# A change to a kernel

A Trainium2 kernel in Tile for eight cores. Each change is traced through the code before it is run; then its result is given, and at the end why.

## The inputs

From the reference program:

~~~python
kernel_name = 'mk_decoder_postln_d1_seqx_r4_a7bde1'
~~~

The reference program's inputs, by name, type and shape, before any split over the cores:

~~~text
x: bfloat16 [16, 100, 256]
ctx_1024: bfloat16 [16, 361, 256]
L0_attn_Wq: bfloat16 [256, 256]
L0_attn_bq: bfloat16 [256]
L0_attn_Wk: bfloat16 [256, 256]
L0_attn_bk: bfloat16 [256]
L0_attn_Wv: bfloat16 [256, 256]
L0_attn_bv: bfloat16 [256]
L0_attn_Wo: bfloat16 [256, 256]
L0_attn_bo: bfloat16 [256]
L0_attn_Wd: bfloat16 [64, 64]
L0_attn_bd: bfloat16 [64]
L0_attn_Wg: bfloat16 [64, 256]
L0_attn_bg: bfloat16 [64]
L0_attn_Wgp: bfloat16 [256, 64]
L0_attn_bgp: bfloat16 [256]
L0_xattn_Wq: bfloat16 [256, 256]
L0_xattn_bq: bfloat16 [256]
L0_xattn_Wkv: bfloat16 [256, 512]
L0_xattn_bkv: bfloat16 [512]
L0_xattn_Wout: bfloat16 [256, 256]
L0_xattn_bout: bfloat16 [256]
L0_ffn_W_r: bfloat16 [256, 256]
L0_ffn_W_k: bfloat16 [256, 256]
L0_ffn_W_v: bfloat16 [256, 256]
L0_ffn_mu_r: bfloat16 [256]
L0_ffn_mu_k: bfloat16 [256]
~~~

## The kernel

This version passes the check below.

~~~python
import contextlib
import concourse.bass as bass
from concourse import mybir
F = mybir.dt.float32
B = mybir.dt.bfloat16
A = mybir.AluOpType
AF = mybir.ActivationFunctionType
AX = mybir.AxisListType
T = 100
D = 256
LC = 361
CH = (128, 128, 105)
EPS = 1e-5
def input_shard_spec():
    mesh = ("core_a", "core_b", "hbm")
    return {"x": (mesh, None, None), "ctx_1024": (mesh, None, None)}
def kernel(tc, ins, outs):
    nc = tc.nc
    out = outs[0]
    V, S, PE, G = nc.vector, nc.scalar, nc.tensor, nc.gpsimd
    with contextlib.ExitStack() as stack:
        sb = stack.enter_context(tc.sbuf_pool(name="sb", bufs=1))
        wk = stack.enter_context(tc.sbuf_pool(name="wk", bufs=2))
        ps = stack.enter_context(tc.psum_pool(name="ps", bufs=8))
        stack.enter_context(nc.allow_low_precision("bf16 operands"))
        stack.enter_context(nc.allow_non_contiguous_dma("small vectors"))
        def bank(shape, dt=F):
            return ps.tile(shape, dt, name="bank", tag="bank")
        ident = sb.tile([128, 128], B, name="ident")
        ones = sb.tile([128, 200], B, name="ones")
        ind = sb.tile([128, 8], F, name="ind")
        zrow = sb.tile([1, 272], B, name="zrow")
        nhalf = sb.tile([128, 1], F, name="nhalf")
        par = sb.tile([128, 2], F, name="par")
        warm = sb.tile([1, 1], F, name="warm")
        x = sb.tile([T, 2, D], B, name="x")
        wq = sb.tile([128, 2, D], B, name="wq")
        wkk = sb.tile([128, 2, D], B, name="wkk")
        brows = sb.tile([1, 4, D], B, name="brows")
        NR = 6
        rows = sb.tile([NR, D], B, name="rows")
        R_BV, R_MUR, R_MUK, R_BGP, R_BD, R_BG = range(NR)
        bdw = sb.tile([128, 128], B, name="bdw")
        wg = sb.tile([64, D], B, name="wg")
        wgp = sb.tile([128, 2, 64], B, name="wgp")
        bkv2 = sb.tile([2, D], B, name="bkv2")
        wkv = sb.tile([128, 2, 2 * D], B, name="wkv")
        wxq = sb.tile([128, 2, D], B, name="wxq")
        wxo = sb.tile([128, 2, D], B, name="wxo")
        ctxT = sb.tile([128, 2, 736], B, name="ctxT")
        ctxt2 = sb.tile([128, 2, 16], B, name="ctxt2")
        v = sb.tile([T, 2, 8, 33], B, name="v")
        vaug = sb.tile([128, 2, 3, 16, 17], B, name="vaug")
        x2T = [sb.tile([128, 2, 128], B, name=f"x2T{b}") for b in range(2)]
        ptT = {(b, c): sb.tile([T, 432], B, name=f"ptT{b}{c}") for b in range(2) for c in range(2)}
        pT = [sb.tile([128, 3, 4, 432], B, name=f"pT{b}") for b in range(2)]
        qx = {(c, b): sb.tile([128, 416], B, name=f"qx{c}{b}") for c in range(2) for b in range(2)}
        xT = sb.tile([128, 2, 2, T], B, name="xT")
        wqT = sb.tile([128, 2, D], B, name="wqT")
        wkT = sb.tile([128, 2, D], B, name="wkT")
        kT = sb.tile([128, 2, 2, T], B, name="kT")
        BIAS = ("L0_attn_bq", "L0_attn_bo", "L0_xattn_bout", "L0_xattn_bq")
        sg = {}
        def row(r, key, n=D, off=0):
            nc.gpsimd.dma_start(out=rows[r : r + 1, off : off + n], in_=ins[key][:].unsqueeze(0))
        def wT(key):
            t = sb.tile([128, 2, D], B, name=key + "_T")
            nc.sync.dma_start_transpose(out=t[:], in_=ins[key][:, :])
            return t
        stack.enter_context(tc.manual_schedule())
        nc.sync.dma_start(out=x[:], in_=ins["x"].rearrange("b s d -> s b d"))
        nc.scalar.dma_start(out=wq[:], in_=ins["L0_attn_Wq"].rearrange("(c p) i -> p c i", p=128))
        nc.sync.dma_start(out=wkk[:], in_=ins["L0_attn_Wk"].rearrange("(c p) i -> p c i", p=128))
        nc.gpsimd.dma_start(out=brows[:, 0, :], in_=ins[BIAS[0]][:].unsqueeze(0))
        V.memset(ones[:], 1.0)
        V.memset(ident[:], 1.0)
        G.affine_select(out=ident[:], in_=ident[:], pattern=[[1, 128]], compare_op=A.is_equal,
                        fill=0.0, base=0, channel_multiplier=-1)
        V.memset(ind[:], 1.0)
        G.affine_select(out=ind[:], in_=ind[:], pattern=[[-16, 8]], compare_op=A.is_ge,
                        fill=0.0, base=0, channel_multiplier=1)
        G.affine_select(out=ind[:], in_=ind[:], pattern=[[16, 8]], compare_op=A.is_ge,
                        fill=0.0, base=15, channel_multiplier=-1)
        V.memset(rows[:], 0.0)
        V.memset(nhalf[:], -0.5)
        V.memset(bdw[:], 0.0)
        for b in range(2):
            for c in range(2):
                V.memset(qx[c, b][:], 0.0)
        V.tensor_reduce(out=par[:], in_=ind[:].rearrange("p (j t) -> p t j", t=2), axis=AX.X, op=A.add)
        V.memset(v[:, :, :, 32:33], 1.0)
        wvT = wT("L0_attn_Wv")
        ctxf = ins["ctx_1024"].rearrange("b s d -> (b s) d")
        nc.sync.dma_start_transpose(out=ctxT[:, :, 0:720], in_=ctxf[0:720, :])
        nc.sync.dma_start_transpose(out=ctxt2[:], in_=ctxf[706:722, :])
        woT = wT("L0_attn_Wo")
        wrT = wT("L0_ffn_W_r")
        wfkT = wT("L0_ffn_W_k")
        wfvT = wT("L0_ffn_W_v")
        nc.scalar.dma_start(out=wkv[:], in_=ins["L0_xattn_Wkv"].rearrange("(c p) o -> p c o", p=128))
        S.activation(out=warm[:], in_=nhalf[0:1], func=AF.Exp)
        nc.gpsimd.dma_start(out=wg[:], in_=ins["L0_attn_Wg"][:, :])
        nc.gpsimd.dma_start(out=wgp[:], in_=ins["L0_attn_Wgp"].rearrange("(c p) i -> p c i", p=128))
        row(R_BG, "L0_attn_bg", 64)
        row(R_BGP, "L0_attn_bgp")
        row(R_BD, "L0_attn_bd", 64)
        row(R_BD, "L0_attn_bd", 64, 64)
        row(R_BV, "L0_attn_bv")
        row(R_MUR, "L0_ffn_mu_r")
        row(R_MUK, "L0_ffn_mu_k")
        nc.gpsimd.dma_start(out=bdw[0:64, 0:64], in_=ins["L0_attn_Wd"][:, :])
        nc.gpsimd.dma_start(out=bdw[64:128, 64:128], in_=ins["L0_attn_Wd"][:, :])
        for i in range(1, 4):
            nc.gpsimd.dma_start(out=brows[:, i, :], in_=ins[BIAS[i]][:].unsqueeze(0))
        nc.gpsimd.dma_start(out=bkv2[:], in_=ins["L0_xattn_bkv"].rearrange("(a b) -> a b", a=2))
        for b in range(2):
            for c in range(2):
                G.memset(ptT[b, c][:, 400:432], 0.0)
        G.memset(vaug[:, :, :, :, 16:17], 1.0)
        G.memset(zrow[:], 0.0)
        for b in range(2):
            G.memset(pT[b][:, :, :, 400:432], 0.0)
            G.memset(x2T[b][:, :, 0:1], 0.0)
        qp, kp = {}, {}
        def qbias(co):
            qp[co] = bank([128, 2, T])
            PE.matmul(out=qp[co][:].rearrange("p b q -> p (b q)"), lhsT=brows[0:1, 0, 128 * co : 128 * co + 128],
                      rhs=ones[0:1, 0:200], start=True, stop=False)
        def qproj(co):
            for ci in range(2):
                PE.matmul(out=qp[co][:], lhsT=wqT[:, ci, 128 * co : 128 * co + 128], rhs=xT[:, ci], start=False, stop=ci == 1)
        def kproj(co):
            kp[co] = bank([128, 2, T])
            for ci in range(2):
                PE.matmul(out=kp[co][:], lhsT=wkT[:, ci, 128 * co : 128 * co + 128], rhs=xT[:, ci], start=ci == 0, stop=ci == 1)
        def qxcopy(co, b, eng):
            for j in range(4):
                r = slice(32 * j, 32 * j + 32)
                eng(out=qx[co, b][r, T * j : T * j + T], in_=qp[co][r, b, :])
        pt = bank([128, 200])
        for i in range(11):
            PE.matmul(out=pt[:], lhsT=ones[:, 0:128], rhs=ones[:, 0:200], start=True, stop=True)
        pt = bank([128, 2, 2, T], B)
        for c in range(2):
            for b in range(2):
                PE.transpose(out=pt[:, c, b, :], in_=x[:, b, 128 * c : 128 * c + 128], identity=ident[0:T, 0:T])
        V.tensor_copy(out=xT[:], in_=pt[:])
        qbias(0)
        qbias(1)
        for src, dst, eng, pt in ((wq, wqT, S.copy, bank([128, 2, D], B)), (wkk, wkT, V.tensor_copy, bank([128, 2, D], B))):
            for ci in range(2):
                for co in range(2):
                    PE.transpose(out=pt[:, ci, 128 * co : 128 * co + 128],
                                 in_=src[:, co, 128 * ci : 128 * ci + 128], identity=ident[:])
            eng(out=dst[:], in_=pt[:])
        nc.scalar.dma_start(out=wxq[:], in_=ins["L0_xattn_Wq"].rearrange("(c p) o -> p c o", p=128))
        nc.scalar.dma_start(out=wxo[:], in_=ins["L0_xattn_Wout"].rearrange("(c p) o -> p c o", p=128))
        sg = {}
        pl = {}
        def scores(b, c):
            p = bank([128, 3, T])
            for t in range(3):
                PE.matmul(out=p[:, t, :], lhsT=qx[c, b][:, 128 * t : 128 * t + 128], rhs=kT[:, c, b, :], start=True, stop=True)
            s = sb.tile([128, 3, T], F, name=f"s{b}{c}")
            S.copy(out=s[:], in_=p[:])
            sg[b, c] = [s[:, t, :] for t in range(3)]
        def scores_left():
            p = bank([128, T])
            for b in range(2):
                for c in range(2):
                    r = 32 * (2 * b + c)
                    PE.matmul(out=p[r : r + 32, :], lhsT=qx[c, b][:, 384:416], rhs=kT[:, c, b, :],
                              start=True, stop=True, tile_position=(0, r))
            s = sb.tile([128, T], F, name="sl")
            S.copy(out=s[:], in_=p[:])
            sg["l"] = [s[:]]
        qproj(0)
        kproj(0)
        qproj(1)
        kproj(1)
        qxcopy(0, 0, S.copy)
        V.tensor_copy(out=kT[:, 0], in_=kp[0][:])
        V.tensor_copy(out=kT[:, 1], in_=kp[1][:])
        scores(0, 0)
        qxcopy(1, 0, V.tensor_copy)
        qxcopy(0, 1, S.copy)
        scores(0, 1)
        qxcopy(1, 1, S.copy)
        scores_left()
        scale = 32 ** -0.5
        def topk_softmax(key):
            s = sg[key]
            n = len(s)
            nm = f"{key}".replace("(", "").replace(")", "").replace(", ", "")
            m8 = sb.tile([128, n, 8], F, name="m8" + nm)
            ng = sb.tile([128, n], F, name="ng" + nm)
            e = sb.tile([128, n, T], B, name="e" + nm)
            r = sb.tile([128, n, T], F, name="r" + nm)
            m8b = sb.tile([128, n, 8], F, name="m8b" + nm)
            p = sb.tile([128, n, T], B, name="p" + nm)
            pl[key] = p
            for t in range(n):
                V.max(out=m8[:, t, :], in_=s[t])
                yield
            V.tensor_scalar(out=ng[:], in0=m8[:, :, 0], scalar1=-scale, scalar2=None, op0=A.mult)
            for t in range(n):
                S.activation(out=e[:, t, :], in_=s[t], func=AF.Exp, bias=ng[:, t : t + 1], scale=scale)
            yield
            for t in range(n + 1):
                if t < n:
                    V.match_replace(out=r[:, t, :], in_to_replace=m8[:, t, :], in_values=s[t], imm_value=-3e38)
                    yield
                if t > 0:
                    V.max(out=m8b[:, t - 1, :], in_=r[:, t - 1, :])
                    yield
            for t in range(n):
                V.scalar_tensor_tensor(out=p[:, t, :], in0=s[t], scalar=m8b[:, t, 1:2], in1=e[:, t, :],
                                       op0=A.is_ge, op1=A.mult)
                yield
        def run(g, n=None):
            for _ in range(1000 if n is None else n):
                if next(g, run) is run:
                    return
        def vproj():
            vp = bank([T, 2, 8, 32])
            for b in range(2):
                for ci in range(2):
                    PE.matmul(out=vp[:, b].rearrange("k h d -> k (h d)"), lhsT=xT[:, ci, b, :], rhs=wvT[:, ci, :],
                              start=ci == 0, stop=ci == 1)
            S.copy(out=v[:, :, :, 0:32], in_=vp[:])
        woe = [None, None]
        brow = [None, None]
        ii32 = sb.tile([128, 128], B, name="bdmi")
        cols = sb.tile([128, 2, NR], F, name="cols")
        xm = sb.tile([128, 2, 2], B, name="xm")
        wgT = sb.tile([128, 2, 64], B, name="wgT")
        wgpT = sb.tile([64, 2, 128], B, name="wgpT")
        g = sb.tile([128, 2, 2], F, name="g")
        gd = sb.tile([128, 2, 2], B, name="gd")
        bvc = sb.tile([128, 2], B, name="bvc")
        def gate_a():
            pt = bank([128, 128], B)
            for c in range(2):
                PE.transpose(out=pt[:, 64 * c : 64 * c + 64], in_=wg[:, 128 * c : 128 * c + 128], identity=ident[0:64, 0:64])
            S.copy(out=wgT[:].rearrange("p c i -> p (c i)"), in_=pt[:])
            pt = bank([64, 2, 128], B)
            for c in range(2):
                PE.transpose(out=pt[:, c, :], in_=wgp[:, c, :], identity=ident[:])
            S.copy(out=wgpT[:].rearrange("p c i -> p (c i)"), in_=pt[:].rearrange("p c i -> p (c i)"))
            pm = bank([128, 2, 2])
            for c in range(2):
                for b in range(2):
                    PE.matmul(out=pm[:, c, b : b + 1], lhsT=x[:, b, 128 * c : 128 * c + 128], rhs=ones[0:T, 0:1],
                              start=True, stop=True)
            V.tensor_scalar(out=xm[:], in0=pm[:], scalar1=1.0 / T, scalar2=None, op0=A.mult)
        def gate_b():
            pt = bank([128, 2, NR], B)
            for c in range(2):
                PE.transpose(out=pt[:, c, :], in_=rows[:, 128 * c : 128 * c + 128], identity=ident[0:NR, 0:NR])
            S.copy(out=cols[:], in_=pt[:])
            ph = bank([64, 2])
            for c in range(2):
                PE.matmul(out=ph[:], lhsT=wgT[:, c, :], rhs=xm[:, c, :], start=c == 0, stop=c == 1)
            hb = sb.tile([64, 1], F, name="hb")
            G.tensor_scalar(out=hb[:], in0=cols[0:64, 0, R_BG : R_BG + 1], scalar1=0.5, scalar2=None, op0=A.mult)
            th = sb.tile([64, 2], F, name="th")
            S.activation(out=th[:], in_=ph[:], func=AF.Tanh, bias=hb[:], scale=0.5)
            sg_ = sb.tile([64, 2], B, name="sgm")
            G.tensor_scalar(out=sg_[:], in0=th[:], scalar1=0.5, scalar2=0.5, op0=A.mult, op1=A.add)
            G.tensor_tensor(out=ii32[:], in0=bdw[:], in1=ident[:], op=A.subtract)
            G.tensor_copy(out=bvc[:], in_=cols[:, :, R_BV])
            return sg_
        def gate_c(sg_):
            pg = bank([128, 2, 2])
            for c in range(2):
                PE.matmul(out=pg[:, c, :], lhsT=wgpT[:, c, :], rhs=sg_[:], start=True, stop=True)
            for c in range(2):
                V.tensor_scalar(out=g[:, c, :], in0=pg[:, c, :], scalar1=cols[:, c, R_BGP : R_BGP + 1], scalar2=None, op0=A.add)
            G.tensor_scalar(out=gd[:], in0=g[:], scalar1=cols[:, 0, R_BD : R_BD + 1], scalar2=None, op0=A.mult)
        def gate_d(b):
            gw = sb.tile([128, 2, D], B, name=f"gw{b}")
            pw = bank([128, 2, D])
            for c in range(2):
                S.activation(out=gw[:, c, :], in_=woT[:, c, :], func=AF.Copy, scale=g[:, c, b : b + 1])
            for c in range(2):
                PE.matmul(out=pw[:, c, :], lhsT=ident[:], rhs=woT[:, c, :], start=True, stop=False)
                PE.matmul(out=pw[:, c, :], lhsT=ii32[:], rhs=gw[:, c, :], start=False, stop=True)
            w = sb.tile([128, 2, D], B, name=f"woe{b}")
            S.copy(out=w[:], in_=pw[:])
            woe[b] = w
            pb = bank([1, D])
            PE.matmul(out=pb[:], lhsT=ones[0:1, 0:1], rhs=brows[:, 1, :], start=True, stop=False)
            for c in range(2):
                PE.matmul(out=pb[:], lhsT=gd[:, c, b : b + 1], rhs=woT[:, c, :], start=False, stop=False)
            for c in range(2):
                PE.matmul(out=pb[:], lhsT=bvc[:, c : c + 1], rhs=w[:, c, :], start=False, stop=c == 1)
            br = sb.tile([1, D], B, name=f"brow{b}")
            S.copy(out=br[:], in_=pb[:])
            brow[b] = br
        kxT = sb.tile([128, 2, 2, 384], B, name="kxT")
        xbrow = sb.tile([1, D], B, name="xbrow")
        wvx = wkv[:].rearrange("p c (o s) -> p c s o", s=2)
        def context_k(b):
            for hf in range(2):
                p = bank([128, LC])
                for ci in range(2):
                    PE.matmul(out=p[:], lhsT=wvx[:, ci, 0, 128 * hf : 128 * hf + 128],
                              rhs=ctxT[:, ci, LC * b : LC * b + LC], start=ci == 0, stop=ci == 1)
                S.copy(out=kxT[:, hf, b, 0:LC], in_=p[:])
        def context_v(b):
            for ch in range(3):
                n = CH[ch]
                p = bank([n, 16, 16])
                for ci in range(2):
                    PE.matmul(out=p[:].rearrange("k h d -> k (h d)"),
                              lhsT=ctxT[:, ci, LC * b + 128 * ch : LC * b + 128 * ch + n],
                              rhs=wvx[:, ci, 1, :], start=ci == 0, stop=ci == 1)
                S.copy(out=vaug[0:n, b, ch, :, 0:16], in_=p[:])
        def context_b():
            pt = bank([128, 2], B)
            PE.transpose(out=pt[:], in_=bkv2[:].rearrange("a (o s) -> a s o", s=2)[:, 1, :], identity=ident[0:2, 0:2])
            xbv = sb.tile([128, 2], B, name="xbv")
            S.copy(out=xbv[:], in_=pt[:])
            pb = bank([1, D])
            PE.matmul(out=pb[:], lhsT=ones[0:1, 0:1], rhs=brows[:, 2, :], start=True, stop=False)
            for c in range(2):
                PE.matmul(out=pb[:], lhsT=xbv[:, c : c + 1], rhs=wxo[:, c, :], start=False, stop=c == 1)
            S.copy(out=xbrow[:], in_=pb[:])
        wr2 = sb.tile([128, 2, 2, D], B, name="wr2")
        wk2 = sb.tile([128, 2, 2, D], B, name="wk2")
        wv5 = sb.tile([128, 2, D], B, name="wv5")
        def ffn_weights():
            om = sb.tile([128, 2, 2], F, name="om")
            G.tensor_scalar(out=om[:], in0=cols[:, :, R_MUR : R_MUK + 1], scalar1=-1.0, scalar2=1.0, op0=A.mult, op1=A.add)
            for i, (src, dst) in enumerate(((wrT, wr2), (wfkT, wk2))):
                for c in range(2):
                    V.tensor_scalar(out=dst[:, 0, c, :], in0=src[:, c, :], scalar1=cols[:, c, R_MUR + i : R_MUR + i + 1],
                                    scalar2=None, op0=A.mult)
                    yield
                    V.tensor_scalar(out=dst[:, 1, c, :], in0=src[:, c, :], scalar1=om[:, c, i : i + 1],
                                    scalar2=None, op0=A.mult)
                    yield
            V.tensor_scalar(out=wv5[:], in0=wfvT[:], scalar1=0.5, scalar2=None, op0=A.mult)
            yield
        def transposed(b, xn, dst, eng):
            pt = bank([128, 2, T], B)
            for c in range(2):
                PE.transpose(out=pt[:, c, :], in_=xn[:, 128 * c : 128 * c + 128], identity=ident[0:T, 0:T])
            eng(out=dst, in_=pt[:])
        def layernorm_a(y, nm):
            st = wk.tile([T, 6], F, name="st" + nm)
            V.bn_stats(out=st[:], in_=y)
            mv = wk.tile([T, 2], F, name="mv" + nm)
            V.bn_aggr(out=mv[:], in_=st[:])
            ve = wk.tile([T, 1], F, name="ve" + nm)
            V.tensor_scalar(out=ve[:], in0=mv[:, 1:2], scalar1=EPS, scalar2=None, op0=A.add)
            rs = wk.tile([T, 1], F, name="rs" + nm)
            G.tensor_tensor(out=rs[:], in0=ve[:], in1=nhalf[0:T], op=A.pow)
            return y, mv, rs
        def layernorm_b(ln, dst):
            y, mv, rs = ln
            V.tensor_scalar(out=dst, in0=y, scalar1=mv[:, 0:1], scalar2=rs[:], op0=A.subtract, op1=A.mult)
        def project_a(b, xres, bias):
            y = bank([T, D])
            PE.matmul(out=y[:], lhsT=ones[0:1, 0:T], rhs=bias[:], start=True, stop=False)
            for c in range(2):
                PE.matmul(out=y[:, 128 * c : 128 * c + 128], lhsT=xres[:, c, :], rhs=ident[:], start=False, stop=False)
            return y
        def project_b(y, aT, w):
            for c in range(2):
                PE.matmul(out=y[:], lhsT=aT[:, c, :], rhs=w[:, c, :], start=False, stop=c == 1)
        def self_t(b, c, t0, t1):
            pt = bank([T, 416], B)
            for t in range(t0, t1):
                if t < 3:
                    PE.transpose(out=pt[:, 128 * t : 128 * t + 128], in_=pl[b, c][:, t, :], identity=ident[:])
                else:
                    r = 32 * (2 * b + c)
                    PE.transpose(out=pt[:, 384:416], in_=pl["l"][r : r + 32, 0, :], identity=ident[r : r + 32, r : r + 32],
                                 tile_position=(r, 0))
            a, z = 128 * t0, min(128 * t1, 400)
            S.copy(out=ptT[b, c][:, a:z], in_=pt[:, a:z])
        def self_pv(b, c):
            u = bank([128, 4, 33])
            for j in range(4):
                PE.matmul(out=u[:, j, :], lhsT=ptT[b, c][:, T * j : T * j + 128], rhs=v[:, b, 4 * c + j, :], start=True, stop=True)
            return u
        def normalized(u, nh, d, an):
            rd = wk.tile([T, nh, 1], F, name=f"rd{d}")
            V.reciprocal(out=rd[:], in_=u[0:T, :, d : d + 1])
            V.tensor_tensor(out=an, in0=u[0:T, :, 0:d], in1=rd[:].to_broadcast([T, nh, d]), op=A.mult)
        def cross_q(b, x1T):
            qp = bank([128, 2, T])
            for hf in range(2):
                PE.matmul(out=qp[:, hf, :], lhsT=brows[0:1, 3, 128 * hf : 128 * hf + 128], rhs=ones[0:1, 0:T], start=True, stop=False)
                for ci in range(2):
                    PE.matmul(out=qp[:, hf, :], lhsT=wxq[:, ci, 128 * hf : 128 * hf + 128], rhs=x1T[:, ci, :],
                              start=False, stop=ci == 1)
            qe = sb.tile([128, 2, 2, T], B, name=f"qe{b}")
            V.tensor_scalar(out=qe[:, 0], in0=qp[:], scalar1=par[:, 0:1], scalar2=None, op0=A.mult)
            S.activation(out=qe[:, 1], in_=qp[:], func=AF.Copy, scale=par[:, 1:2])
            return qe
        def cross_scores(b, qe, ch):
            n = CH[ch]
            for j in range(4):
                r = slice(32 * j, 32 * j + 32)
                p = bank([128, 2, 2, T])
                for hf in range(2):
                    PE.matmul(out=p[0:n, hf], lhsT=kxT[r, hf, b, 128 * ch : 128 * ch + n],
                              rhs=qe[r, :, hf, :], start=True, stop=True, tile_position=(32 * j, 0))
                S.activation(out=pT[b][0:n, ch, j, 0:400], in_=p[0:n].rearrange("k a t q -> k (a t q)"), func=AF.Exp, scale=0.25)
        def cross_pv(b, u, ch):
            n = CH[ch]
            if ch == 0:
                PE.matmul(out=u[:].rearrange("q h d -> q (h d)"), lhsT=zrow[0:1, 0:128], rhs=zrow[0:1, 0:272], start=True, stop=False)
            for j in range(4):
                for hf in range(2):
                    for pr in range(2):
                        h = 8 * hf + 2 * j + pr
                        o = 200 * hf + 100 * pr
                        PE.matmul(out=u[:, h, :], lhsT=pT[b][0:n, ch, j, o : o + 128], rhs=vaug[0:n, b, ch, h, :],
                                  start=False, stop=ch == 2 and h == 15)
        mine = sb.tile([T, 2, D], B, name="mine")
        x1, x1T, x2, y3 = {}, {}, {}, {}
        order = ((0, 0), (0, 1), "l", (1, 0), (1, 1))
        tk = {k: topk_softmax(k) for k in order}
        filler = [tk[1, 0], tk[1, 1], ffn_weights()]
        def fill(n):
            while n and filler:
                if next(filler[0], fill) is fill:
                    filler.pop(0)
                else:
                    n -= 1
        def self_chain(b, gap):
            an = wk.tile([T, 2, 4, 32], B, name="an8")
            aT = wk.tile([128, 2, T], B, name="aT8")
            for c in range(2):
                self_t(b, c, 0, 2)
                self_t(b, c, 2, 4)
                u = self_pv(b, c)
                gap(3)
                normalized(u, 4, 32, an[:, c])
                pa = bank([128, T], B)
                PE.transpose(out=pa[:], in_=an[:, c].rearrange("q h d -> q (h d)"), identity=ident[0:T, 0:T])
                S.copy(out=aT[:, c, :], in_=pa[:])
            y = project_a(b, xT[:, :, b, :], brow[b])
            project_b(y, aT, woe[b])
            gap(3)
            ln = layernorm_a(y[:], f"a{b}")
            gap(4)
            x1[b] = sb.tile([T, D], B, name=f"x1{b}")
            layernorm_b(ln, x1[b][:])
            x1T[b] = sb.tile([128, 2, T], B, name=f"x1T{b}")
            transposed(b, x1[b], x1T[b][:], S.copy)
            gap(5)
        def cross_tail(b, u, gap):
            an = wk.tile([T, 16, 16], B, name="an16")
            aT = wk.tile([128, 2, T], B, name="aT16")
            normalized(u, 16, 16, an[:])
            transposed(b, an[:].rearrange("q h d -> q (h d)"), aT[:], V.tensor_copy)
            y = project_a(b, x1T[b], xbrow)
            project_b(y, aT, wxo)
            ln = layernorm_a(y[:], f"b{b}")
            x2[b] = sb.tile([T, D], B, name=f"x2{b}")
            layernorm_b(ln, x2[b][:])
        def ffn(b):
            t = x2T[b]
            transposed(b, x2[b], t[:, :, 1 : T + 1], V.tensor_copy)
            kp = bank([128, 2, T])
            for co in range(2):
                for i in range(4):
                    c, sh = i % 2, i // 2
                    PE.matmul(out=kp[:, co, :], lhsT=wk2[:, sh, c, 128 * co : 128 * co + 128],
                              rhs=t[:, c, 1 - sh : T + 1 - sh], start=i == 0, stop=i == 3)
            kr = wk.tile([128, 2, T], B, name=f"kr{b}")
            S.activation(out=kr[:], in_=kp[:], func=AF.Relu)
            rp = bank([T, D])
            for i in range(4):
                c, sh = i % 2, i // 2
                PE.matmul(out=rp[:], lhsT=t[:, c, 1 - sh : T + 1 - sh], rhs=wr2[:, sh, c, :], start=i == 0, stop=i == 3)
            ks = wk.tile([128, 2, T], B, name=f"ks{b}")
            V.tensor_tensor(out=ks[:], in0=kr[:], in1=kr[:], op=A.mult)
            vp = bank([T, D])
            for c in range(2):
                PE.matmul(out=vp[:], lhsT=ks[:, c, :], rhs=wv5[:, c, :], start=c == 0, stop=c == 1)
            th = wk.tile([T, D], F, name=f"thr{b}")
            S.activation(out=th[:], in_=rp[:], func=AF.Tanh, scale=0.5)
            z = wk.tile([T, D], F, name=f"z{b}")
            V.scalar_tensor_tensor(out=z[:], in0=th[:], scalar=1.0, in1=vp[:], op0=A.add, op1=A.mult)
            y = wk.tile([T, D], F, name=f"y3{b}")
            V.tensor_tensor(out=y[:], in0=z[:], in1=x2[b][:], op=A.add)
            layernorm_b(layernorm_a(y[:], f"c{b}"), mine[:, b, :])
        run(tk[0, 0], 4)
        scores(1, 0)
        scores(1, 1)
        vproj()
        gate_a()
        run(tk[0, 0], 6)
        run(tk["l"], 2)
        run(tk[0, 1], 4)
        run(tk[0, 0])
        sgm = gate_b()
        run(tk["l"], 2)
        run(tk[0, 1], 6)
        gate_c(sgm)
        context_k(0)
        run(tk["l"])
        run(tk[0, 1])
        gate_d(0)
        context_v(0)
        self_chain(0, fill)
        gate_d(1)
        qe0 = cross_q(0, x1T[0])
        fill(1)
        cross_scores(0, qe0, 0)
        V.tensor_copy(out=ctxT[:, :, 720:722], in_=ctxt2[:, :, 14:16])
        u0 = bank([128, 16, 17])
        cross_scores(0, qe0, 1)
        cross_pv(0, u0, 0)
        context_k(1)
        cross_scores(0, qe0, 2)
        cross_pv(0, u0, 1)
        context_b()
        cross_pv(0, u0, 2)
        fill(100)
        context_v(1)
        self_chain(1, lambda n: None)
        cross_tail(0, u0, None)
        qe1 = cross_q(1, x1T[1])
        cross_scores(1, qe1, 0)
        u1 = bank([128, 16, 17])
        cross_scores(1, qe1, 1)
        cross_pv(1, u1, 0)
        cross_scores(1, qe1, 2)
        cross_pv(1, u1, 1)
        ffn(0)
        cross_pv(1, u1, 2)
        big = sb.tile([T, 8, 2, D], B, name="big")
        cc = stack.enter_context(tc.collective(replica_groups=[list(range(8))], shared_outs=[big[:]], sems=2))
        cross_tail(1, u1, None)
        ffn(1)
        for b in range(2):
            inc = cc.remote_dma_broadcast_einops(big[:, :, b, :], mine[:, b, :], remote_sem=cc.sems[b], repeat="R p f -> S p R f")
            cc.wait_inc(cc.sems[b], inc, acquire=[big[:, :, b, :]])
            nc.sync.dma_start(out=out.rearrange("(r b) s d -> b s r d", b=2)[b], in_=big[:, :, b, :])
~~~

## The check

Each version is built for the chip and then run in the instruction-level simulator with its race detector on. The run must end, and the outputs must be finite and agree with the reference within bounds. A version can fail by a data race, a semaphore race, a deadlock, NaN or inf, wrong values, a read of memory that it has not written, or a refusal by the build. The simulator fills memory that was never written with NaN and refuses most reads of bytes that still belong to an earlier tile. Tile gives a tile its slot at its first write; tiles of one tag take their slots in the order in which the code first writes them, while other ready work may be reordered; a deadlock over slots is found when the kernel is built.

## Change 1, to the kernel above

~~~diff
--- before.py
+++ after.py
@@ -137,9 +137,6 @@
             for j in range(4):
                 r = slice(32 * j, 32 * j + 32)
                 eng(out=qx[co, b][r, T * j : T * j + T], in_=qp[co][r, b, :])
-        pt = bank([128, 200])
-        for i in range(11):
-            PE.matmul(out=pt[:], lhsT=ones[:, 0:128], rhs=ones[:, 0:200], start=True, stop=True)
         pt = bank([128, 2, 2, T], B)
         for c in range(2):
             for b in range(2):
@@ -147,12 +144,15 @@
         V.tensor_copy(out=xT[:], in_=pt[:])
         qbias(0)
         qbias(1)
-        for src, dst, eng, pt in ((wq, wqT, S.copy, bank([128, 2, D], B)), (wkk, wkT, V.tensor_copy, bank([128, 2, D], B))):
+        def wtrans(src, dst, co, eng):
+            pt = bank([128, 2, 128], B)
             for ci in range(2):
-                for co in range(2):
-                    PE.transpose(out=pt[:, ci, 128 * co : 128 * co + 128],
-                                 in_=src[:, co, 128 * ci : 128 * ci + 128], identity=ident[:])
-            eng(out=dst[:], in_=pt[:])
+                PE.transpose(out=pt[:, ci, :], in_=src[:, co, 128 * ci : 128 * ci + 128], identity=ident[:])
+            eng(out=dst[:, :, 128 * co : 128 * co + 128], in_=pt[:])
+        wtrans(wq, wqT, 0, S.copy)
+        wtrans(wkk, wkT, 0, V.tensor_copy)
+        wtrans(wq, wqT, 1, S.copy)
+        wtrans(wkk, wkT, 1, V.tensor_copy)
         nc.scalar.dma_start(out=wxq[:], in_=ins["L0_xattn_Wq"].rearrange("(c p) o -> p c o", p=128))
         nc.scalar.dma_start(out=wxo[:], in_=ins["L0_xattn_Wout"].rearrange("(c p) o -> p c o", p=128))
         sg = {}
@@ -252,7 +252,7 @@
                 for b in range(2):
                     PE.matmul(out=pm[:, c, b : b + 1], lhsT=x[:, b, 128 * c : 128 * c + 128], rhs=ones[0:T, 0:1],
                               start=True, stop=True)
-            V.tensor_scalar(out=xm[:], in0=pm[:], scalar1=1.0 / T, scalar2=None, op0=A.mult)
+            S.activation(out=xm[:], in_=pm[:], func=AF.Copy, scale=1.0 / T)
         def gate_b():
             pt = bank([128, 2, NR], B)
             for c in range(2):
@@ -369,7 +369,7 @@
         def project_b(y, aT, w):
             for c in range(2):
                 PE.matmul(out=y[:], lhsT=aT[:, c, :], rhs=w[:, c, :], start=False, stop=c == 1)
-        def self_t(b, c, t0, t1):
+        def self_t(b, c, t0, t1, eng):
             pt = bank([T, 416], B)
             for t in range(t0, t1):
                 if t < 3:
@@ -379,7 +379,7 @@
                     PE.transpose(out=pt[:, 384:416], in_=pl["l"][r : r + 32, 0, :], identity=ident[r : r + 32, r : r + 32],
                                  tile_position=(r, 0))
             a, z = 128 * t0, min(128 * t1, 400)
-            S.copy(out=ptT[b, c][:, a:z], in_=pt[:, a:z])
+            eng(out=ptT[b, c][:, a:z], in_=pt[:, a:z])
         def self_pv(b, c):
             u = bank([128, 4, 33])
             for j in range(4):
@@ -398,7 +398,10 @@
                               start=False, stop=ci == 1)
             qe = sb.tile([128, 2, 2, T], B, name=f"qe{b}")
             V.tensor_scalar(out=qe[:, 0], in0=qp[:], scalar1=par[:, 0:1], scalar2=None, op0=A.mult)
-            S.activation(out=qe[:, 1], in_=qp[:], func=AF.Copy, scale=par[:, 1:2])
+            if b == 0:
+                S.activation(out=qe[:, 1], in_=qp[:], func=AF.Copy, scale=par[:, 1:2])
+            else:
+                V.tensor_scalar(out=qe[:, 1], in0=qp[:], scalar1=par[:, 1:2], scalar2=None, op0=A.mult)
             return qe
         def cross_scores(b, qe, ch):
             n = CH[ch]
@@ -422,37 +425,20 @@
                                   start=False, stop=ch == 2 and h == 15)
         mine = sb.tile([T, 2, D], B, name="mine")
         x1, x1T, x2, y3 = {}, {}, {}, {}
-        order = ((0, 0), (0, 1), "l", (1, 0), (1, 1))
-        tk = {k: topk_softmax(k) for k in order}
-        filler = [tk[1, 0], tk[1, 1], ffn_weights()]
+        tk = {k: topk_softmax(k) for k in ((0, 0), (0, 1), "l")}
         def fill(n):
             while n and filler:
                 if next(filler[0], fill) is fill:
                     filler.pop(0)
                 else:
                     n -= 1
-        def self_chain(b, gap):
-            an = wk.tile([T, 2, 4, 32], B, name="an8")
-            aT = wk.tile([128, 2, T], B, name="aT8")
-            for c in range(2):
-                self_t(b, c, 0, 2)
-                self_t(b, c, 2, 4)
-                u = self_pv(b, c)
-                gap(3)
-                normalized(u, 4, 32, an[:, c])
-                pa = bank([128, T], B)
-                PE.transpose(out=pa[:], in_=an[:, c].rearrange("q h d -> q (h d)"), identity=ident[0:T, 0:T])
-                S.copy(out=aT[:, c, :], in_=pa[:])
-            y = project_a(b, xT[:, :, b, :], brow[b])
-            project_b(y, aT, woe[b])
-            gap(3)
-            ln = layernorm_a(y[:], f"a{b}")
-            gap(4)
-            x1[b] = sb.tile([T, D], B, name=f"x1{b}")
-            layernorm_b(ln, x1[b][:])
-            x1T[b] = sb.tile([128, 2, T], B, name=f"x1T{b}")
-            transposed(b, x1[b], x1T[b][:], S.copy)
-            gap(5)
+        an8 = [sb.tile([T, 2, 4, 32], B, name=f"an8{b}") for b in range(2)]
+        aT8 = [sb.tile([128, 2, T], B, name=f"aT8{b}") for b in range(2)]
+        def self_n(b, c, u, eng):
+            normalized(u, 4, 32, an8[b][:, c])
+            pa = bank([128, T], B)
+            PE.transpose(out=pa[:], in_=an8[b][:, c].rearrange("q h d -> q (h d)"), identity=ident[0:T, 0:T])
+            eng(out=aT8[b][:, c, :], in_=pa[:])
         def cross_tail(b, u, gap):
             an = wk.tile([T, 16, 16], B, name="an16")
             aT = wk.tile([128, 2, T], B, name="aT16")
@@ -473,7 +459,10 @@
                     PE.matmul(out=kp[:, co, :], lhsT=wk2[:, sh, c, 128 * co : 128 * co + 128],
                               rhs=t[:, c, 1 - sh : T + 1 - sh], start=i == 0, stop=i == 3)
             kr = wk.tile([128, 2, T], B, name=f"kr{b}")
-            S.activation(out=kr[:], in_=kp[:], func=AF.Relu)
+            if b == 0:
+                V.tensor_scalar(out=kr[:], in0=kp[:], scalar1=0.0, scalar2=None, op0=A.max)
+            else:
+                S.activation(out=kr[:], in_=kp[:], func=AF.Relu)
             rp = bank([T, D])
             for i in range(4):
                 c, sh = i % 2, i // 2
@@ -491,43 +480,75 @@
             V.tensor_tensor(out=y[:], in0=z[:], in1=x2[b][:], op=A.add)
             layernorm_b(layernorm_a(y[:], f"c{b}"), mine[:, b, :])
         run(tk[0, 0], 4)
-        scores(1, 0)
-        scores(1, 1)
         vproj()
         gate_a()
         run(tk[0, 0], 6)
         run(tk["l"], 2)
         run(tk[0, 1], 4)
+        context_k(0)
         run(tk[0, 0])
         sgm = gate_b()
+        self_t(0, 0, 0, 3, S.copy)
         run(tk["l"], 2)
         run(tk[0, 1], 6)
+        scores(1, 0)
+        scores(1, 1)
+        tk[1, 0], tk[1, 1] = topk_softmax((1, 0)), topk_softmax((1, 1))
+        filler = [tk[1, 0], tk[1, 1], ffn_weights()]
         gate_c(sgm)
-        context_k(0)
         run(tk["l"])
+        self_t(0, 0, 3, 4, S.copy)
+        context_v(0)
+        u = self_pv(0, 0)
         run(tk[0, 1])
+        self_t(0, 1, 0, 2, S.copy)
+        self_n(0, 0, u, S.copy)
+        self_t(0, 1, 2, 4, S.copy)
         gate_d(0)
-        context_v(0)
-        self_chain(0, fill)
+        u = self_pv(0, 1)
+        fill(3)
+        y = project_a(0, xT[:, :, 0, :], brow[0])
+        self_n(0, 1, u, S.copy)
+        project_b(y, aT8[0], woe[0])
         gate_d(1)
+        fill(4)
+        ln = layernorm_a(y[:], "a0")
+        context_k(1)
+        fill(5)
+        x1[0] = sb.tile([T, D], B, name="x10")
+        layernorm_b(ln, x1[0][:])
+        x1T[0] = sb.tile([128, 2, T], B, name="x1T0")
+        transposed(0, x1[0], x1T[0][:], S.copy)
+        fill(4)
         qe0 = cross_q(0, x1T[0])
-        fill(1)
+        context_v(1)
         cross_scores(0, qe0, 0)
-        V.tensor_copy(out=ctxT[:, :, 720:722], in_=ctxt2[:, :, 14:16])
+        fill(100)
+        self_t(1, 0, 0, 3, V.tensor_copy)
+        self_t(1, 0, 3, 4, V.tensor_copy)
+        cross_scores(0, qe0, 1)
+        self_t(1, 1, 0, 3, V.tensor_copy)
+        self_t(1, 1, 3, 4, V.tensor_copy)
         u0 = bank([128, 16, 17])
-        cross_scores(0, qe0, 1)
         cross_pv(0, u0, 0)
-        context_k(1)
+        ua = self_pv(1, 0)
         cross_scores(0, qe0, 2)
+        ub = self_pv(1, 1)
+        self_n(1, 0, ua, V.tensor_copy)
+        self_n(1, 1, ub, V.tensor_copy)
+        y = project_a(1, xT[:, :, 1, :], brow[1])
+        project_b(y, aT8[1], woe[1])
         cross_pv(0, u0, 1)
+        ln = layernorm_a(y[:], "a1")
         context_b()
+        x1[1] = sb.tile([T, D], B, name="x11")
+        layernorm_b(ln, x1[1][:])
+        x1T[1] = sb.tile([128, 2, T], B, name="x1T1")
+        transposed(1, x1[1], x1T[1][:], V.tensor_copy)
         cross_pv(0, u0, 2)
-        fill(100)
-        context_v(1)
-        self_chain(1, lambda n: None)
-        cross_tail(0, u0, None)
         qe1 = cross_q(1, x1T[1])
         cross_scores(1, qe1, 0)
+        cross_tail(0, u0, None)
         u1 = bank([128, 16, 17])
         cross_scores(1, qe1, 1)
         cross_pv(1, u1, 0)
~~~

### Trace

1. Hunks in order.
- Warm-up loop removed: one "bank" tile and eleven matmuls go.
- `wtrans`: four half-width "bank" tiles replace two full ones; it writes halves of `wqT` and `wkT`.
- `gate_a`: `xm` is now written by ScalarE.
- `self_t` gains `eng`.
- `cross_q`: for b = 1, `qe[:, 1]` is written by VectorE.
- `tk` and `filler` are split; `self_chain` becomes `an8`/`aT8` in `sb` plus `self_n`.
- `ffn`: `kr` by VectorE max for b = 0.
- Main sequence reordered: `scores(1, ·)`, `context_k`, `context_v`, `self_t`, `self_pv` and `cross_tail(0)` move. The line `V.tensor_copy(out=ctxT[:, :, 720:722], in_=ctxt2[:, :, 14:16])` is on the minus side.

2. Warm-up removal. Does anything need that bank? Its `pt` was never read and the name is rebound at once. The next tile opens with transposes that write all of `pt[:, c, b, :]` before `xT` is copied. Nothing hangs on the loop.

3. `wtrans`. The old form put `src[:, co, 128*ci...]` transposed at `dst[:, ci, 128*co...]`. The new form puts it in `pt[:, ci, :]` and copies `pt[:]` to `dst[:, :, 128*co : 128*co+128]`. For co=0, ci=1 this is rows from `src[:, 0, 128:256]` to `dst[:, 1, 0:128]`, identical. All four (src, co) pairs are called before `qproj(0)`. Each transpose run is 128 bf16, of even length and starting on a 4-byte boundary, as the Trainium skill's PSUM page requires for elements to land at their own addresses.

4. Do the PSUM slots starve early? In order of first write: `pt`, `qp[0]`, `qp[1]`, four `wtrans` tiles, `kp[0]`, which makes eight. `kp[1]` then needs a released one; `pt` was released by the `xT` copy and the `wtrans` tiles by their copies. At `scores(0, 0)` the live ones are `qp[0]` and `qp[1]`, with both `kp` already copied. If slots went strictly round, `scores(0, 0)` would meet `qp[0]`, whose last reader `qxcopy(0, 1, S.copy)` comes later. Slots come from a free pool, though, so the four finished `wtrans` slots serve.

5. Engine swaps.
- `S.activation(out=xm[:], in_=pm[:], func=AF.Copy, scale=1.0 / T)` reads PSUM and writes SBUF, which ScalarE may do.
- `V.tensor_scalar(out=qe[:, 1], ..., scalar1=par[:, 1:2])` has one PSUM tensor and an fp32 pointer scalar, the form already used for `qe[:, 0]` with column 0.
- `op0=A.max` with 0.0 equals Relu.
- `eng(out=ptT..., in_=pt[:, a:z])` on VectorE reads bf16 PSUM at even offsets.
None of these writes PSUM narrowly.

6. `self_t` ranges. With (0, 3), a=0 and z=min(384, 400)=384, and the tile holds columns 0:384 from t=0..2. With (3, 4), a=384 and z=400 from a fresh bank whose 384:416 is written by the "l" transpose. (0, 2) and (2, 4) give 0:256 and 256:400. Every copied column is written in its own tile. `ptT[...][:, 400:432]` still comes from the GpSimd memset, so `self_pv`'s last slice 300:428 is covered.

7. Are the generators far enough along? A three-tile key yields 3+1+6+3=13 times, and "l" yields 1+1+2+1=5. `run(tk[0, 0])` exhausts before `self_t(0, 0, 0, 3)`; `run(tk["l"])` before `self_t(0, 0, 3, 4)`; `run(tk[0, 1])` before `self_t(0, 1, ...)`. `filler` holds 13+13+9=35 steps; fills of 3, 4, 5 and 4 take 16, and `fill(100)` ends it before `self_t(1, 0, ...)`. `tk[1, 0]` is created after `scores(1, 0)` sets `sg`. `ffn_weights` needs `cols`, set in `gate_b`. `fill` looks up `filler` only when called, after its assignment.

8. Later PSUM life. At its fullest around `self_n(1, ·)`: `u0`, `ua`, `ub`, a `cross_scores` tile awaiting Exp, and `pa`. Then `y` joins while `ua` and `ub` go. That stays under eight. `u0` remains live past `qe1` and `cross_scores(1, qe1, 0)`, with one `p` at a time in program order. No cycle appears. `y`'s open group has its own bank, so `gate_d(1)`'s `start=True` clears nothing of it.

9. Names and moved producers. `brow[0]` and `woe[0]` come from `gate_d(0)` before `project_a(0, ...)`; `brow[1]` from `gate_d(1)` before `project_a(1, ...)`; `xbrow` from `context_b()` before `cross_tail(0)`; `x1T[1]` before `cross_q(1, ...)`. These hold.

10. The removed `ctxT` copy: who writes columns 720:722 now? The writers of `ctxT` are the transpose `out=ctxT[:, :, 0:720]` and, formerly, the deleted VectorE copy. No plus line carries it. `ctxt2` is still loaded by `ctxf[706:722, :]`, whose columns 14:16 are rows 720 and 721, but no one reads it.

11. Who reads those columns? `context_k(0)` reads 0:361, and `context_v(0)` ends at 256+105=361; both are fine. `context_k(1)` has `rhs=ctxT[:, ci, LC * b : LC * b + LC]`, which is 361:722. `context_v(1)` at ch=2 reads 361+256=617 to 722. Both include 720 and 721 for ci=0 and ci=1, from an SBUF tile of width 736 never filled there. `ctxT` has its own name in a bufs=1 pool, so no earlier tile of that tag supplies bytes.

12. Consequence. The first such read is the first matmul of `context_k(1)`, placed after `layernorm_a(y[:], "a0")`. The operand is NaN filler; if let through, `kxT[:, hf, 1, 359:361]` becomes NaN, then the scores, the exponentials and batch 1's output. This holds on every schedule, since no writer exists.

13. Weighing. Everything else traced closes. The single fault is certain: the copy that supplied the last two context rows is gone while both consumers for b=1 remain. It is met first as a read of unwritten `ctxT` bytes; its visible form could also be NaN further on. The forecast is failure by the unwritten read, with NaN as the near alternative.

Verdict before the run: it reads memory that it has not written, or goes out of bounds (chance of passing: 3 in 100).

### Result

The version read memory that it had not written, or went out of bounds.

~~~text
concourse.bass_interp.WorkerFailure: Worker process crashed during simulation: 1 (exit code 1), 2 (exit code 1), 3 (exit code 1), 4 (exit code 1), 5 (exit code 1), 6 (exit code 1), 7 (exit code 1), 8 (exit code 1)
Worker 1 raised RuntimeError: Attempt to read data for sbuf tensor ctxT_122 (id: 25) accessed memory that's partially uninitialized
(The other workers' errors are in this exception's `raised`, and on stderr.)
~~~

## Trying a fix

Steps 10 and 11 found this fault. The message's `ctxT_122` is the tile `ctxT`, and "partially uninitialized" matches columns 720:722 inside `context_k(1)`'s 361:722. Restoring the deleted `ctxt2` copy directly before that call supplies them to `context_k(1)` and `context_v(1)` alike.

~~~diff
--- before.py
+++ after.py
@@ -514,4 +514,5 @@
         fill(4)
         ln = layernorm_a(y[:], "a0")
+        V.tensor_copy(out=ctxT[:, :, 720:722], in_=ctxt2[:, :, 14:16])
         context_k(1)
         fill(5)
~~~

The copy moves context rows 720 and 721 into place before both batch 1 consumers, so every column they read is written. It takes no new tile or PSUM bank, and its only source is a transpose loaded early, so no wait cycle arises. The remaining risk is a second fault in the reordered sequence that the crash hid; the bank counts and producers traced there close. Chance of passing: 91 in 100.

The patched version passed the check.

The pass confirms that the missing copy was the only fault the check met, and that the reordered calls and bank use hold together; no run tested those hunks singly, and the patched version was not run on a chip. The patch cures the fault, since the true rows 720 and 721 arrive, and takes back nothing of the change but the deletion of that copy. Any place in the main sequence before `context_k(1)` and after the load of `ctxt2` would do.

## Why change 1 failed

The rule, from the check's text, is that bytes must be written before they are read. In the starting kernel the copy out of `ctxt2` stood ahead of `context_k(1)` and so protected both consumers of batch 1.

A chip would be harmed, by the code itself: keys 359 and 360 of batch 1 would come from whatever SBUF held. This was not run on a chip.

The trace in hindsight. The forecast was right. Step 10 decided it, by asking who still writes columns 720:722 of `ctxT`; step 11 supplied the readers, and its 361 + 256 = 617 and 617 + 105 = 722 recount correctly.

Step 8 is false in "`y`'s open group has its own bank, so `gate_d(1)`'s `start=True` clears nothing of it": `project_b(y, aT8[0], woe[0])` ends with `stop=c == 1` before `gate_d(1)`, so the group is already closed there. What falls inside the open group is `self_n(0, 1, u, S.copy)`, whose transpose goes to its own bank.

Step 7's counts of 13, 5, 9, 35 and 16 hold. The result settles the doubt in steps 12 and 13: the read is refused before any NaN is reported. The patched version passed, which bears out the conclusions of steps 4, 8 and 9 that no slot deadlock and no missing producer remain.

To carry over. When a change rewrites a long call sequence, list every minus line that is a bare instruction and find it among the plus lines; for one that is missing, compare the columns still written with the largest slice that a remaining reader takes, here 720 against 722.
